# A change to a kernel

A Trainium2 kernel in Tile for eight cores. Each change is traced through the code before it is run; then its result is given, and at the end why.

## The inputs

From the reference program:

~~~python
kernel_name = 'mk_adj_resnorm_d1_adj_r2_60206b'
_drawn_inputs = setup_float32
def setup_float32(seed: int=0):
    np.random.seed(seed)
    _w = jnp.asarray
    def _rec_inputs():
        import jax
        import jax.numpy as jnp
        _gk = jax.random.key(0)
        x = 7.22e-05 + 1 * jax.random.normal(jax.random.fold_in(_gk, 1), (128, 128, 256), jnp.float32)
        _a = jax.random.bernoulli(jax.random.fold_in(_gk, 2), 0.125, (128, 128, 128))
        _a = jnp.logical_or(_a, jnp.swapaxes(_a, -1, -2))
        _a = jnp.logical_or(_a, jnp.eye(128, dtype=bool))
        _af = _a.astype(jnp.float32)
        _af = _af * jax.random.uniform(jax.random.fold_in(_gk, 3), (128, 128, 128), jnp.float32, 0.05, 1)
        adj = _af
        return (x, adj)
    x, adj = _rec_inputs()
    def _L0_gnn_setup():
        import jax, jax.numpy as jnp
        import numpy as np
        EPS_LN = 1e-05
        def hypergraph_conv(x, adj, W, b):
            N, C, _ = adj.shape
            H = (adj != 0).astype(x.dtype)
            w = adj.reshape(N, -1)[:, :C]
            xw = jnp.einsum('ncd,hd->nch', x, W)
            Dn = jnp.einsum('nce,ne->nc', H, w)
            Dn = jnp.where(Dn > 0, 1.0 / Dn, 0.0)
            Be = H.sum(axis=1)
            Be = jnp.where(Be > 0, 1.0 / Be, 0.0)
            m = Be[:, :, None] * jnp.einsum('nce,nch->neh', H, xw)
            out = Dn[:, :, None] * jnp.einsum('nce,neh->nch', H, m)
            return out + b
        def layer_norm(x, g, b):
            mu = jnp.mean(x, axis=-1, keepdims=True)
            var = jnp.var(x, axis=-1, keepdims=True)
            return (x - mu) * jax.lax.rsqrt(var + EPS_LN) * g + b
        key = jax.random.key(0)
        ks = jax.random.split(key, 4)
        N, C, Din, Dh, Dout = (16, 512, 256, 512, 256)
        x = jax.random.normal(ks[0], (N, C, Din), dtype=jnp.float32)
        adj = jax.random.uniform(ks[1], (N, C, C), dtype=jnp.float32, minval=0.1, maxval=1.0)
        W1 = jax.random.normal(ks[2], (Dh, Din), dtype=jnp.float32) * (1.0 / np.sqrt(Din))
        b1 = jnp.zeros((Dh,), dtype=jnp.float32)
        gamma = jnp.ones((Dh,), dtype=jnp.float32)
        beta = jnp.zeros((Dh,), dtype=jnp.float32)
        W2 = jax.random.normal(ks[3], (Dout, Dh), dtype=jnp.float32) * (1.0 / np.sqrt(Dh))
        b2 = jnp.zeros((Dout,), dtype=jnp.float32)
        return {'x': x, 'adj': adj, 'W1': W1, 'b1': b1, 'gamma': gamma, 'beta': beta, 'W2': W2, 'b2': b2}
    _L0_gnn_all = _L0_gnn_setup()
    _L0_gnn_in = {k: v for k, v in _L0_gnn_all.items() if k in ('W1', 'b1', 'gamma', 'beta', 'W2', 'b2')}
    del _L0_gnn_all
    return {'x': x, 'adj': adj, 'L0_gnn_W1': _L0_gnn_in['W1'], 'L0_gnn_b1': _L0_gnn_in['b1'], 'L0_gnn_gamma': _L0_gnn_in['gamma'], 'L0_gnn_beta': _L0_gnn_in['beta'], 'L0_gnn_W2': _L0_gnn_in['W2'], 'L0_gnn_b2': _L0_gnn_in['b2']}
def setup_float32(seed=0):
    import zlib
    import numpy as np
    out = dict(_drawn_inputs(seed))
    spreads = {'L0_gnn_b1': (0.0, 0.1),
     'L0_gnn_gamma': (1.0, 0.2),
     'L0_gnn_beta': (0.0, 0.1),
     'L0_gnn_b2': (0.0, 0.545)}
    factors = {}
    for name, (base, spread) in spreads.items():
        noise = np.random.default_rng([zlib.crc32(name.encode()), seed]).standard_normal(out[name].shape)
        drawn = base * np.exp(spread * noise) if base else spread * noise
        out[name] = jnp.asarray(drawn.astype(out[name].dtype))
    for name, factor in factors.items():
        out[name] = (out[name] * factor).astype(out[name].dtype)
    return out
def setup_inputs():
    return {k: jnp.asarray(v).astype(jnp.bfloat16) for k, v in setup_float32(0).items()}
~~~

## The kernel

This version passes the check below. Lines that stand in the diff are not repeated here, as marked.

~~~python
from concourse import bass, mybir
from concourse.libnrt import ArmIdentity, get_dma_mask_from_physical
import contextlib
AF = mybir.ActivationFunctionType
ALU = mybir.AluOpType
BF = mybir.dt.bfloat16
F32 = mybir.dt.float32
ENG = mybir.EngineType
NCORE = 8
NG = 16
C = 128
D = 256
HID = 512
# ... lines 14 to 22 stand in the diff
    W1, b1 = ins["L0_gnn_W1"], ins["L0_gnn_b1"]
    gamma, beta = ins["L0_gnn_gamma"], ins["L0_gnn_beta"]
    W2, b2 = ins["L0_gnn_W2"], ins["L0_gnn_b2"]
    out = outs[0]
    is0 = nc.sync.partition_id() == 0
    with contextlib.ExitStack() as st:
# ... lines 29 to 38 stand in the diff
        prow = const.tile([12, 128], BF, name="prow")
        W1_sb = const.tile([128, 4, D], BF, name="W1_sb")
        W2_sb = const.tile([128, 2, HID], BF, name="W2_sb")
        b2row = const.tile([1, G, D], BF, name="b2row")
        def load(a, b):
            nc.sync.dma_start(out=adj_sb[:, a:b, :], in_=adj[a:b].rearrange("n c e -> c n e"))
            nc.sync.dma_start(out=x_sb[:, a:b, :], in_=x[a:b].rearrange("n c e -> c n e"))
        nc.scalar.dma_start(out=wrow[:], in_=adj[:, 0, :])
        nc.scalar.dma_start(out=prow[0:4, :], in_=gamma[:].rearrange("(b p) -> b p", p=128))
        nc.scalar.dma_start(out=prow[4:8, :], in_=beta[:].rearrange("(b p) -> b p", p=128))
        nc.scalar.dma_start(out=prow[8:12, :], in_=b1[:].rearrange("(b p) -> b p", p=128))
        for k in range(G):
            nc.scalar.dma_start(out=b2row[:, k, :], in_=b2[:].unsqueeze(0))
        load(0, 2)
        nc.sync.dma_start(out=W1_sb[:], in_=W1.rearrange("(b p) d -> p b d", p=128))
        load(2, 4)
        nc.sync.dma_start(out=W2_sb[:], in_=W2.rearrange("(b p) d -> p b d", p=128))
        load(4, 8)
        load(8, 16)
        ident = const.tile([128, 128], BF, name="ident")
        ident2 = const.tile([128, 128], BF, name="ident2")
        ones = const.tile([128, 128], BF, name="ones")
        twos = const.tile([128, 128], BF, name="twos")
        navg = const.tile([128, 128], BF, name="navg")
        epst = const.tile([128, 1], F32, name="epst")
        nc.vector.memset(epst[:], EPS)
        nc.vector.memset(ones[:], 1.0)
        nc.vector.memset(twos[:], 2.0)
        nc.vector.memset(navg[:], -1.0 / HID)
        warm = const.tile([128, 1], F32, name="warm")
        nc.scalar.activation(out=warm[:], in_=epst[:], func=AF.Sqrt)
        nc.gpsimd.affine_select(out=ident[:], in_=ones[:], compare_op=ALU.is_equal, fill=0.0,
# ... lines 71 to 79 stand in the diff
        W1T = const.tile([128, 2, HID], BF, name="W1T")
        W2T = const.tile([128, 4, D], BF, name="W2T")
        W2g = const.tile([128, 4, D], BF, name="W2g")
# ... lines 83 to 273 stand in the diff
        for k in range(256):
            a = ArmIdentity(k, n=256)
            _PHYS[(k // 128, int(a.logical) % 128)] = a
    return _PHYS[(node, logical % 128)]
def target(arm, r=0):
    lg = int(arm.logical)
    return _arm_of(int(arm) // 128, lg - lg % 8 + r)
def nmask(arm, r):
    src, dst = target(arm, r), target(arm, 0)
    return bin(get_dma_mask_from_physical(src.pa.phys, dst.pa.phys)).count("1")
~~~

## The check

Each version is built for the chip and then run in the instruction-level simulator with its race detector on. The run must end, and the outputs must be finite and agree with the reference within bounds. A version can fail by a data race, a semaphore race, a deadlock, NaN or inf, wrong values, a read of memory that it has not written, or a refusal by the build. The simulator fills memory that was never written with NaN and refuses most reads of bytes that still belong to an earlier tile. Tile gives a tile its slot at its first write; tiles of one tag take their slots in the order in which the code first writes them, while other ready work may be reordered; a deadlock over slots is found when the kernel is built.

## Change 1, to the kernel above

~~~diff
--- before.py
+++ after.py
@@ -14,9 +14,56 @@
 G = 2
 NGR = NG // G
 EPS = 1e-5
+PIECES = [(0, 1), (2, 3), (4, 5), (6,), (7,)]
 def input_shard_spec():
     axes = ("core_a", "core_b", "hbm")
     return {"x": (axes, None, None), "adj": (axes, None, None)}
+class Op:
+    def __init__(self, name, alts, deps, prio, opens=None, frees=None):
+        self.name, self.alts, self.deps, self.prio = name, alts, deps, prio
+        self.opens, self.frees = opens, frees
+        self.start = self.end = self.eng = None
+LAT = {"pe": 200, "act": 140, "dve": 130, "pool": 170, "load": 0}
+def plan(ops, banks, slack):
+    free = {"pe": 0, "act": 0, "dve": 0, "pool": 0, "load": 0}
+    slots = {k: [0] * n for k, n in banks.items()}
+    held = {}
+    left = list(ops)
+    order = []
+    while left:
+        cand = []
+        for op in left:
+            if any(d.end is None for d in op.deps):
+                continue
+            t = max([d.end + LAT[d.eng] if (d.eng, e0) != ("pe", "pe") else d.end
+                     for d in op.deps for e0 in [next(iter(op.alts))]] or [0])
+            if op.opens:
+                s = slots[op.opens[0]]
+                if not s:
+                    continue
+                t = max(t, min(s))
+            fins = {e: max(t, free[e]) + dur for e, (dur, _) in op.alts.items()}
+            e = min(fins, key=fins.get)
+            cand.append((max(t, free[e]), op.prio, e, op))
+        first = min(c[0] for c in cand)
+        best = None
+        for c in cand:
+            if c[0] <= first + slack and (best is None or c[1] < best[1]):
+                best = c
+        t, _, e, op = best
+        dur = op.alts[e][0]
+        op.eng, op.start, op.end = e, t, t + dur
+        free[e] = op.end
+        if op.opens:
+            s = slots[op.opens[0]]
+            s.remove(min(s))
+            held[op.opens[1]] = op.opens[0]
+        if op.frees:
+            slots[held.pop(op.frees)].append(op.end + LAT[e])
+        left.remove(op)
+        order.append(op)
+    order.sort(key=lambda o: o.start)
+    return order
 def kernel(tc, ins, outs):
     nc = tc.nc
     x, adj = ins["x"], ins["adj"]
@@ -29,10 +76,11 @@
         const = st.enter_context(tc.tile_pool(name="const", bufs=1))
         work = st.enter_context(tc.tile_pool(name="work", bufs=3))
         ps = st.enter_context(tc.tile_pool(name="ps", bufs=1, space=bass.MemoryType.PSUM))
-        recv = [const.tile([128, NCORE, G, D], BF, name=f"recv{g}") for g in range(NGR)]
+        recv = [const.tile([128, NCORE, G * len(p), D], BF, name=f"recv{k}") for k, p in enumerate(PIECES)]
+        osb = [const.tile([128, G * len(p), D], BF, name=f"osb{k}") for k, p in enumerate(PIECES)]
         cc = st.enter_context(tc.collective(
             replica_groups=[list(range(NCORE))],
-            shared_outs=[r[:] for r in recv], sems=NGR))
+            shared_outs=[r[:] for r in recv], sems=len(PIECES)))
         adj_sb = const.tile([128, NG, C], BF, name="adj_sb")
         x_sb = const.tile([128, NG, D], BF, name="x_sb")
         wrow = const.tile([NG, C], BF, name="wrow")
@@ -71,9 +119,7 @@
                                 base=0, pattern=[[-1, 128]], channel_multiplier=1)
         nc.gpsimd.affine_select(out=ident2[:], in_=twos[:], compare_op=ALU.is_equal, fill=0.0,
                                 base=0, pattern=[[-1, 128]], channel_multiplier=1)
-        BUFS = {"sa": 2, "pu": 3, "pz": 1, "py": 1, "pm": 1}
-        def bank(name):
-            return ps.tile([128, 512], F32, name=name, tag=name, bufs=BUFS[name])
+        BUFS = {"sa": 2, "pu": 2, "pz": 1, "py": 2, "pm": 1}
         pcol = const.tile([128, 12], F32, name="pcol")
         wcol = const.tile([128, NG], BF, name="wcol")
         gcol, becol, b1col = pcol[:, 0:4], pcol[:, 4:8], pcol[:, 8:12]
@@ -83,191 +129,340 @@
         W2c = const.tile([128, 4, D], BF, name="W2c")
         brep = const.tile([128, 4, 128], BF, name="brep")
         tbc = const.tile([128, D], F32, name="tbc")
-        def params():
-            pp = bank("pm")
-            nc.tensor.matmul(pp[:, 16:32], lhsT=wrow[:], rhs=ident[0:NG, 0:NG], start=True, stop=True)
-            nc.tensor.matmul(pp[:, 0:12], lhsT=prow[:], rhs=ident[0:12, 0:12], start=True, stop=True)
-            nc.vector.tensor_copy(out=wcol[:], in_=pp[:, 16:32])
-            nc.vector.tensor_copy(out=pcol[:], in_=pp[:, 0:12])
-        def weights1():
-            p = bank("pu")[:].bitcast(BF)
-            for db in range(2):
-                for hb in range(4):
-                    k = db * 4 + hb
-                    nc.tensor.transpose(p[:, k * 128:(k + 1) * 128],
-                                        W1_sb[:, hb, db * 128:(db + 1) * 128], ident[:])
-            nc.vector.tensor_copy(out=W1T[:].rearrange("p a b -> p (a b)"), in_=p)
-        def weights2():
-            p = bank("pz")[:].bitcast(BF)
-            for hb in range(4):
-                for ob in range(2):
-                    k = hb * 2 + ob
-                    nc.tensor.transpose(p[:, k * 128:(k + 1) * 128],
-                                        W2_sb[:, ob, hb * 128:(hb + 1) * 128], ident[:])
-            nc.vector.tensor_copy(out=W2T[:].rearrange("p a b -> p (a b)"), in_=p)
-            for hb in range(4):
-                nc.scalar.activation(out=W2g[:, hb, :], in_=p[:, hb * 256:(hb + 1) * 256], func=AF.Copy,
-                                     scale=gcol[:, hb:hb + 1])
-            nc.gpsimd.tensor_tensor(out=brep[:], in0=ones[:].unsqueeze(1).to_broadcast([128, 4, 128]),
-                                    in1=becol.unsqueeze(2).to_broadcast([128, 4, 128]), op=ALU.mult)
-            p = bank("py")
-            for hb in range(4):
-                nc.tensor.matmul(p[:, 0:256], lhsT=navg[:], rhs=W2g[:, hb, :], start=hb == 0, stop=hb == 3)
-            for hb in range(4):
-                nc.tensor.matmul(p[:, 256:512], lhsT=brep[:, hb, :], rhs=W2T[:, hb, :], start=hb == 0, stop=hb == 3)
-            nc.vector.tensor_tensor(out=W2c[:], in0=p[:, 0:256].unsqueeze(1).to_broadcast([128, 4, D]), in1=W2g[:], op=ALU.add)
-            nc.vector.tensor_copy(out=tbc[:], in_=p[:, 256:512])
         T = {}
+        ops = []
+        def bank(tag, key):
+            T[key] = ps.tile([128, 512], F32, name=tag, tag=tag, bufs=BUFS[tag])
+            return T[key]
+        def sb(name, g, shape, dt=BF, bufs=NGR):
+            T[name, g] = work.tile(shape, dt, name=name, bufs=bufs)
+            return T[name, g]
         def gc(t):
             return t.rearrange("p (a b) -> p a b", a=G)
-        def stage_a(g):
+        def add(name, alts, deps, prio, opens=None, frees=None):
+            op = Op(name, alts, [d for d in deps if d], prio, opens, frees)
+            ops.append(op)
+            return op
+        def mm(n, cols):
+            return n * (27 if cols < 32 else cols * PECOL)
+        nop = (lambda: None)
+        def load_at(t):
+            op = Op("load", {"load": (0, nop)}, [], -1)
+            op.eng, op.start, op.end = "load", t, t
+            return op
+        def params():
+            key = ("pp", 0)
+            def e1():
+                pp = bank("pm", key)
+                nc.tensor.matmul(pp[:, 16:32], lhsT=wrow[:], rhs=ident[0:NG, 0:NG], start=True, stop=True)
+                nc.tensor.matmul(pp[:, 0:12], lhsT=prow[:], rhs=ident[0:12, 0:12], start=True, stop=True)
+            def e2():
+                nc.vector.tensor_copy(out=wcol[:], in_=T[key][:, 16:32])
+                nc.vector.tensor_copy(out=pcol[:], in_=T[key][:, 0:12])
+            a = add("pp", {"pe": (60, e1)}, [load_at(11500)], -5, opens=("pm", key))
+            return add("pcol", {"dve": (160, e2)}, [a], -5, frees=key)
+        def weights1():
+            key = ("w1", 0)
+            def e1():
+                p = bank("pu", key)[:].bitcast(BF)
+                for db in range(2):
+                    for hb in range(4):
+                        k = db * 4 + hb
+                        nc.tensor.transpose(p[:, k * 128:(k + 1) * 128],
+                                            W1_sb[:, hb, db * 128:(db + 1) * 128], ident[:])
+            def e2():
+                nc.vector.tensor_copy(out=W1T[:].rearrange("p a b -> p (a b)"), in_=T[key][:].bitcast(BF))
+            a = add("w1t", {"pe": (860, e1)}, [load_at(13200)], 5, opens=("pu", key))
+            return add("W1T", {"dve": (600, e2)}, [a], 5, frees=key)
+        def weights2(pc):
+            k1, k2 = ("w2", 0), ("w2b", 0)
+            def e1():
+                p = bank("pz", k1)[:].bitcast(BF)
+                for hb in range(4):
+                    for ob in range(2):
+                        k = hb * 2 + ob
+                        nc.tensor.transpose(p[:, k * 128:(k + 1) * 128],
+                                            W2_sb[:, ob, hb * 128:(hb + 1) * 128], ident[:])
+            def e2():
+                nc.vector.tensor_copy(out=W2T[:].rearrange("p a b -> p (a b)"), in_=T[k1][:].bitcast(BF))
+            def e3():
+                for hb in range(4):
+                    nc.scalar.activation(out=W2g[:, hb, :], in_=T[k1][:].bitcast(BF)[:, hb * 256:(hb + 1) * 256],
+                                         func=AF.Copy, scale=gcol[:, hb:hb + 1])
+            def e4():
+                nc.gpsimd.tensor_tensor(out=brep[:], in0=ones[:].unsqueeze(1).to_broadcast([128, 4, 128]),
+                                        in1=becol.unsqueeze(2).to_broadcast([128, 4, 128]), op=ALU.mult)
+            def e5():
+                p = bank("py", k2)
+                for hb in range(4):
+                    nc.tensor.matmul(p[:, 0:256], lhsT=navg[:], rhs=W2g[:, hb, :], start=hb == 0, stop=hb == 3)
+                for hb in range(4):
+                    nc.tensor.matmul(p[:, 256:512], lhsT=brep[:, hb, :], rhs=W2T[:, hb, :],
+                                     start=hb == 0, stop=hb == 3)
+            def e6():
+                nc.vector.tensor_tensor(out=W2c[:], in0=T[k2][:, 0:256].unsqueeze(1).to_broadcast([128, 4, D]),
+                                        in1=W2g[:], op=ALU.add)
+            def e7():
+                nc.vector.tensor_copy(out=tbc[:], in_=T[k2][:, 256:512])
+            a = add("w2t", {"pe": (860, e1)}, [load_at(15300)], 6, opens=("pz", k1))
+            b = add("W2T", {"dve": (600, e2)}, [a], 6)
+            c = add("W2g", {"act": (1432, e3)}, [a, b, pc], 6, frees=k1)
+            d = add("brep", {"pool": (1050, e4)}, [pc], 6)
+            e = add("w2m", {"pe": (1700, e5)}, [b, c, d], 6, opens=("py", k2))
+            f = add("tbc", {"dve": (331, e7)}, [e], 6)
+            return f, add("W2c", {"dve": (1132, e6)}, [e, f], 6, frees=k2)
+        def stage_a(g, pc):
             o = g * G
             s = slice(o, o + G)
-            H = work.tile([128, G, C], BF, name="H")
-            nc.vector.tensor_scalar(out=H[:], in0=adj_sb[:, s, :], scalar1=0.0, scalar2=None, op0=ALU.not_equal)
-            sa = bank("sa")
-            sah = sa[:, 0:128].bitcast(BF)
-            for i in range(G):
-                nc.tensor.transpose(sah[:, i * 128:(i + 1) * 128], H[:, i, :], ident[:])
-            for i in range(G):
-                nc.tensor.matmul(sa[:, 128 + i:129 + i], lhsT=H[:, i, :], rhs=ones[:, 0:1], start=True, stop=True)
-            HT = work.tile([128, G, C], BF, name="HT")
-            nc.vector.tensor_copy(out=HT[:], in_=gc(sah))
-            for i in range(G):
-                nc.tensor.matmul(sa[:, 128 + G + i:129 + G + i], lhsT=HT[:, i, :], rhs=wcol[:, o + i:o + i + 1],
-                                 start=True, stop=True)
-            val = work.tile([128, 2 * G], F32, name="val")
-            nc.vector.tensor_copy(out=val[:], in_=sa[:, 128:128 + 2 * G])
-            safe = work.tile([128, 2 * G], F32, name="safe")
-            nc.vector.scalar_tensor_tensor(out=safe[:], in0=val[:], scalar=0.0, in1=val[:], op0=ALU.is_le, op1=ALU.max)
-            rec = work.tile([128, 2 * G], F32, name="rec")
-            nc.vector.reciprocal(out=rec[:], in_=safe[:])
-            bd = work.tile([128, 2 * G], F32, name="bd")
-            nc.vector.scalar_tensor_tensor(out=bd[:], in0=val[:], scalar=0.0, in1=rec[:], op0=ALU.is_gt, op1=ALU.mult)
-            dg = work.tile([128, G, C], BF, name="dg")
-            nc.gpsimd.tensor_tensor(out=dg[:], in0=ident[:].unsqueeze(1).to_broadcast([128, G, C]),
-                                    in1=bd[:, G:2 * G].unsqueeze(2).to_broadcast([128, G, C]), op=ALU.mult)
-            for i in range(G):
-                nc.tensor.matmul(sa[:, 256 + i * 128:256 + (i + 1) * 128], lhsT=H[:, i, :], rhs=dg[:, i, :],
-                                 start=True, stop=True)
-            HD = work.tile([128, G, C], BF, name="HD")
-            nc.vector.tensor_tensor(out=HD[:], in0=gc(sa[:, 256:512]),
-                                    in1=bd[:, 0:G].unsqueeze(2).to_broadcast([128, G, C]), op=ALU.mult)
-            for i in range(G):
-                nc.tensor.matmul(sa[:, i * 128:(i + 1) * 128], lhsT=HT[:, i, :], rhs=HD[:, i, :], start=True, stop=True)
-            AT = work.tile([128, G, C], BF, name="AT", bufs=4)
-            nc.scalar.copy(out=AT[:], in_=gc(sa[:, 0:256]))
-            px = bank("pu")
-            for db in range(2):
-                for i in range(G):
-                    k = db * G + i
-                    nc.tensor.matmul(px[:, k * 128:(k + 1) * 128], lhsT=x_sb[:, o + i, db * 128:(db + 1) * 128],
-                                     rhs=AT[:, i, :], start=True, stop=True)
-            AX = work.tile([128, 2, G * C], BF, name="AX")
-            nc.scalar.copy(out=AX[:], in_=px[:].rearrange("p (a b) -> p a b", a=2))
-            T[g] = dict(AX=AX, AT=AT)
-        def stage_b(g):
-            AX = T[g]["AX"]
-            R = work.tile([128, 4, G * C], BF, name="R")
-            S = work.tile([128, 4, G * C], BF, name="S")
+            P = PA + g * 10
+            k = ("sa", g)
+            pk = ("px", g)
+            def eH():
+                nc.vector.tensor_scalar(out=sb("H", g, [128, G, C])[:], in0=adj_sb[:, s, :], scalar1=0.0, scalar2=None,
+                                        op0=ALU.not_equal)
+            def eT():
+                sa, H = bank("sa", k), T["H", g]
+                sah = sa[:, 0:128].bitcast(BF)
+                for i in range(G):
+                    nc.tensor.transpose(sah[:, i * 128:(i + 1) * 128], H[:, i, :], ident[:])
+                for i in range(G):
+                    nc.tensor.matmul(sa[:, 128 + i:129 + i], lhsT=H[:, i, :], rhs=ones[:, 0:1], start=True, stop=True)
+            def eHT():
+                nc.vector.tensor_copy(out=sb("HT", g, [128, G, C])[:], in_=gc(T[k][:, 0:128].bitcast(BF)))
+            def eD():
+                for i in range(G):
+                    nc.tensor.matmul(T[k][:, 128 + G + i:129 + G + i], lhsT=T["HT", g][:, i, :],
+                                     rhs=wcol[:, o + i:o + i + 1], start=True, stop=True)
+            def eval_():
+                nc.vector.tensor_copy(out=sb("val", g, [128, 2 * G], F32)[:], in_=T[k][:, 128:128 + 2 * G])
+            def esafe():
+                val = T["val", g]
+                nc.vector.scalar_tensor_tensor(out=sb("safe", g, [128, 2 * G], F32)[:], in0=val[:], scalar=0.0,
+                                               in1=val[:], op0=ALU.is_le, op1=ALU.max)
+            def erec():
+                nc.vector.reciprocal(out=sb("rec", g, [128, 2 * G], F32)[:], in_=T["safe", g][:])
+            def ebd():
+                nc.vector.scalar_tensor_tensor(out=sb("bd", g, [128, 2 * G], F32)[:], in0=T["val", g][:], scalar=0.0,
+                                               in1=T["rec", g][:], op0=ALU.is_gt, op1=ALU.mult)
+            def edg():
+                nc.gpsimd.tensor_tensor(out=sb("dg", g, [128, G, C])[:],
+                                        in0=ident[:].unsqueeze(1).to_broadcast([128, G, C]),
+                                        in1=T["bd", g][:, G:2 * G].unsqueeze(2).to_broadcast([128, G, C]), op=ALU.mult)
+            def edgv():
+                dg = sb("dg", g, [128, G, C])
+                for i in range(G):
+                    nc.vector.tensor_scalar(out=dg[:, i, :], in0=ident[:], scalar1=T["bd", g][:, G + i:G + i + 1],
+                                            scalar2=None, op0=ALU.mult)
+            def epd():
+                for i in range(G):
+                    nc.tensor.matmul(T[k][:, 256 + i * 128:256 + (i + 1) * 128], lhsT=T["H", g][:, i, :],
+                                     rhs=T["dg", g][:, i, :], start=True, stop=True)
+            def eHD():
+                nc.vector.tensor_tensor(out=sb("HD", g, [128, G, C])[:], in0=gc(T[k][:, 256:512]),
+                                        in1=T["bd", g][:, 0:G].unsqueeze(2).to_broadcast([128, G, C]), op=ALU.mult)
+            def eHDa():
+                HD = sb("HD", g, [128, G, C])
+                for i in range(G):
+                    nc.scalar.activation(out=HD[:, i, :], in_=T[k][:, 256 + i * 128:256 + (i + 1) * 128], func=AF.Copy,
+                                         scale=T["bd", g][:, i:i + 1])
+            def epg():
+                for i in range(G):
+                    nc.tensor.matmul(T[k][:, i * 128:(i + 1) * 128], lhsT=T["HT", g][:, i, :],
+                                     rhs=T["HD", g][:, i, :], start=True, stop=True)
+            def eAT():
+                nc.scalar.copy(out=sb("AT", g, [128, G, C])[:], in_=gc(T[k][:, 0:256]))
+            def eATv():
+                nc.vector.tensor_copy(out=sb("AT", g, [128, G, C])[:], in_=gc(T[k][:, 0:256]))
+            def epx():
+                px = bank("pu", pk)
+                for db in range(2):
+                    for i in range(G):
+                        q = db * G + i
+                        nc.tensor.matmul(px[:, q * 128:(q + 1) * 128], lhsT=x_sb[:, o + i, db * 128:(db + 1) * 128],
+                                         rhs=T["AT", g][:, i, :], start=True, stop=True)
+            def eAX():
+                nc.scalar.copy(out=sb("AX", g, [128, 2, G * C])[:], in_=T[pk][:].rearrange("p (a b) -> p a b", a=2))
+            def eAXv():
+                nc.vector.tensor_copy(out=sb("AX", g, [128, 2, G * C])[:], in_=T[pk][:].rearrange("p (a b) -> p a b", a=2))
+            H = add("H", {"dve": (135, eH)}, [load_at(ADJ_AT[g])], P)
+            t = add("T", {"pe": (mm(G, 128) + mm(G, 1), eT)}, [H], P, opens=("sa", k))
+            HT = add("HT", {"dve": (198, eHT)}, [t], P)
+            Dm = add("D", {"pe": (mm(G, 1), eD)}, [HT, pc], P)
+            v = add("val", {"dve": (70, eval_)}, [Dm], P)
+            sf = add("safe", {"dve": (75, esafe)}, [v], P)
+            rc = add("rec", {"dve": (95, erec)}, [sf], P)
+            bd = add("bd", {"dve": (75, ebd)}, [rc], P)
+            dg = add("dg", DGALT(edg, edgv), [bd], P)
+            pd = add("pd", {"pe": (mm(G, 128), epd)}, [dg], P)
+            HD = add("HD", {"dve": (335, eHD), "act": (500, eHDa)}, [pd], P)
+            pg = add("pg", {"pe": (mm(G, 128), epg)}, [HD], P)
+            AT = add("AT", {"act": (264, eAT), "dve": (332, eATv)}, [pg], P, frees=k)
+            px = add("px", {"pe": (mm(2 * G, 128), epx)}, [AT, load_at(X_AT[g])], P, opens=("pu", pk))
+            AX = add("AX", {"act": (478, eAX), "dve": (598, eAXv)}, [px], P, frees=pk)
+            return AT, AX
+        def stage_b(g, AX, w1):
+            P = PB + g * 10
+            Rs, Ss = [], []
             for h2 in range(2):
-                pu = bank("pu")
-                for j in range(2):
+                k = ("pu", g, h2)
+                def eu(k=k, h2=h2):
+                    pu = bank("pu", k)
+                    for j in range(2):
+                        hb = h2 * 2 + j
+                        for db in range(2):
+                            nc.tensor.matmul(pu[:, j * 256:(j + 1) * 256], lhsT=W1T[:, db, hb * 128:(hb + 1) * 128],
+                                             rhs=T["AX", g][:, db, :], start=db == 0, stop=db == 1)
+                def eR(j, k=k, h2=h2):
                     hb = h2 * 2 + j
-                    for db in range(2):
-                        nc.tensor.matmul(pu[:, j * 256:(j + 1) * 256], lhsT=W1T[:, db, hb * 128:(hb + 1) * 128],
-                                         rhs=AX[:, db, :], start=db == 0, stop=db == 1)
-                    nc.scalar.activation(out=R[:, hb, :], in_=pu[:, j * 256:(j + 1) * 256], func=AF.Relu,
+                    if hb == 0:
+                        sb("R", g, [128, 4, G * C])
+                        sb("S", g, [128, 4, G * C])
+                    nc.scalar.activation(out=T["R", g][:, hb, :], in_=T[k][:, j * 256:(j + 1) * 256], func=AF.Relu,
                                          bias=b1col[:, hb:hb + 1])
-                nc.gpsimd.tensor_tensor(out=S[:, h2 * 2:h2 * 2 + 2, :], in0=R[:, h2 * 2:h2 * 2 + 2, :],
-                                        in1=R[:, h2 * 2:h2 * 2 + 2, :], op=ALU.mult)
-            T[g].update(R=R, S=S)
-        def stage_c(g):
+                def eS(eng, h2=h2):
+                    R, S = T["R", g], T["S", g]
+                    q = slice(h2 * 2, h2 * 2 + 2)
+                    eng.tensor_tensor(out=S[:, q, :], in0=R[:, q, :], in1=R[:, q, :], op=ALU.mult)
+                u = add("u", {"pe": (mm(4, 256), eu)}, [AX, w1], P, opens=("pu", k))
+                r0 = add("R", {"act": (358, lambda f=eR: f(0))}, [u] + Rs[:1], P)
+                r1 = add("R", {"act": (358, lambda f=eR: f(1))}, [u, r0], P, frees=k)
+                sq = add("S", SALT(lambda f=eS: f(nc.gpsimd), lambda f=eS: f(nc.vector)), [r0, r1], P)
+                Rs += [r0, r1]
+                Ss.append(sq)
+            return Rs, Ss
+        def stage_c(g, AT, Rs, Ss, tb, w2):
             o = g * G
-            R, S, AT = T[g]["R"], T[g]["S"], T[g]["AT"]
-            pm = bank("pm")
-            for i in range(G):
+            P = PC + g * 10
+            piece = next(i for i, p in enumerate(PIECES) if g in p)
+            ob = (g - PIECES[piece][0]) * G
+            km, kz, ky = ("pm", g), ("pz", g), ("py", g)
+            def epm():
+                pm, R, S = bank("pm", km), T["R", g], T["S", g]
+                for src, c0 in ((R, 0), (S, G)):
+                    for i in range(G):
+                        for hb in range(4):
+                            nc.tensor.matmul(pm[:, c0 + i:c0 + i + 1], lhsT=src[:, hb, i * C:(i + 1) * C],
+                                             rhs=ones[:, 0:1], start=hb == 0, stop=hb == 3)
+            def em1():
+                nc.vector.tensor_copy(out=sb("m1", g, [128, G], F32)[:], in_=T[km][:, 0:G])
+            def emsq():
+                nc.vector.tensor_tensor(out=sb("msq", g, [128, G], F32)[:], in0=T["m1", g][:], in1=T["m1", g][:],
+                                        op=ALU.mult)
+            def ee2():
+                nc.vector.scalar_tensor_tensor(out=sb("e2", g, [128, G], F32)[:], in0=T[km][:, G:2 * G],
+                                               scalar=float(HID), in1=T["msq", g][:], op0=ALU.mult, op1=ALU.max)
+            def evar():
+                nc.vector.tensor_tensor(out=sb("var", g, [128, G], F32)[:], in0=T["e2", g][:], in1=T["msq", g][:],
+                                        op=ALU.subtract)
+            def esd():
+                nc.scalar.activation(out=sb("sd", g, [128, G], F32)[:], in_=T["var", g][:], func=AF.Sqrt,
+                                     bias=epst[:], scale=1.0 / (HID * HID))
+            def ers():
+                nc.vector.reciprocal(out=sb("rs", g, [128, G], F32)[:], in_=T["sd", g][:])
+            def ez(i):
+                if i == 0:
+                    bank("pz", kz)
                 for hb in range(4):
-                    nc.tensor.matmul(pm[:, i:i + 1], lhsT=R[:, hb, i * C:(i + 1) * C], rhs=ones[:, 0:1],
-                                     start=hb == 0, stop=hb == 3)
-            for i in range(G):
-                for hb in range(4):
-                    nc.tensor.matmul(pm[:, G + i:G + i + 1], lhsT=S[:, hb, i * C:(i + 1) * C], rhs=ones[:, 0:1],
-                                     start=hb == 0, stop=hb == 3)
-            m1 = work.tile([128, G], F32, name="m1")
-            nc.vector.tensor_copy(out=m1[:], in_=pm[:, 0:G])
-            msq = work.tile([128, G], F32, name="msq")
-            nc.vector.tensor_tensor(out=msq[:], in0=m1[:], in1=m1[:], op=ALU.mult)
-            e2 = work.tile([128, G], F32, name="e2")
-            nc.vector.scalar_tensor_tensor(out=e2[:], in0=pm[:, G:2 * G], scalar=float(HID), in1=msq[:],
-                                           op0=ALU.mult, op1=ALU.max)
-            var = work.tile([128, G], F32, name="var")
-            nc.vector.tensor_tensor(out=var[:], in0=e2[:], in1=msq[:], op=ALU.subtract)
-            sd = work.tile([128, G], F32, name="sd")
-            nc.scalar.activation(out=sd[:], in_=var[:], func=AF.Sqrt, bias=epst[:], scale=1.0 / (HID * HID))
-            rs = work.tile([128, G], F32, name="rs")
-            nc.vector.reciprocal(out=rs[:], in_=sd[:])
-            Z = work.tile([128, G, D], BF, name="Z")
-            pz = bank("pz")
-            for i in range(G):
-                for hb in range(4):
-                    nc.tensor.matmul(pz[:, i * 256:(i + 1) * 256], lhsT=R[:, hb, i * C:(i + 1) * C],
+                    nc.tensor.matmul(T[kz][:, i * 256:(i + 1) * 256], lhsT=T["R", g][:, hb, i * C:(i + 1) * C],
                                      rhs=W2c[:, hb, :], start=hb == 0, stop=hb == 3)
-            for i in range(G):
-                nc.vector.scalar_tensor_tensor(out=Z[:, i, :], in0=pz[:, i * 256:(i + 1) * 256],
-                                               scalar=rs[:, i:i + 1], in1=tbc[:], op0=ALU.mult, op1=ALU.add)
-            py = bank("py")
-            nc.tensor.matmul(py[:], lhsT=ident2[:], rhs=x_sb[:, o:o + G, :], start=True, stop=False)
-            nc.tensor.matmul(py[:], lhsT=ones[0:1, :], rhs=b2row[:], start=False, stop=False)
-            for i in range(G):
-                nc.tensor.matmul(py[:, i * 256:(i + 1) * 256], lhsT=AT[:, i, :], rhs=Z[:, i, :], start=False, stop=i == G - 1)
-            st6 = work.tile([128, G, 6], F32, name="st6")
-            mv = work.tile([128, G, 2], F32, name="mv")
-            for i in range(G):
-                nc.vector.bn_stats(out=st6[:, i, :], in_=py[:, i * 256:(i + 1) * 256])
-                nc.vector.bn_aggr(out=mv[:, i, :], in_=st6[:, i, :])
-            sd2 = work.tile([128, G], F32, name="sd2")
-            nc.scalar.activation(out=sd2[:], in_=mv[:, :, 1], func=AF.Sqrt, bias=epst[:])
-            rs2 = work.tile([128, G], F32, name="rs2")
-            nc.vector.reciprocal(out=rs2[:], in_=sd2[:])
-            nm = work.tile([128, G], F32, name="nm")
-            nc.vector.scalar_tensor_tensor(out=nm[:], in0=mv[:, :, 0], scalar=-1.0, in1=rs2[:], op0=ALU.mult, op1=ALU.mult)
-            O = work.tile([128, G, D], BF, name="O", bufs=4)
-            for i in range(G):
-                nc.scalar.activation(out=O[:, i, :], in_=py[:, i * 256:(i + 1) * 256], func=AF.Identity,
-                                     bias=nm[:, i:i + 1], scale=rs2[:, i:i + 1])
-            T[g]["O"] = O
+            def eZ(i):
+                if i == 0:
+                    sb("Z", g, [128, G, D])
+                nc.vector.scalar_tensor_tensor(out=T["Z", g][:, i, :], in0=T[kz][:, i * 256:(i + 1) * 256],
+                                               scalar=T["rs", g][:, i:i + 1], in1=tbc[:], op0=ALU.mult, op1=ALU.add)
+            def epre():
+                py = bank("py", ky)
+                nc.tensor.matmul(py[:], lhsT=ident2[:], rhs=x_sb[:, o:o + G, :], start=True, stop=False)
+                nc.tensor.matmul(py[:], lhsT=ones[0:1, :], rhs=b2row[:], start=False, stop=False)
+            def ey(i):
+                nc.tensor.matmul(T[ky][:, i * 256:(i + 1) * 256], lhsT=T["AT", g][:, i, :], rhs=T["Z", g][:, i, :],
+                                 start=False, stop=i == G - 1)
+            def ebn(i):
+                if i == 0:
+                    sb("st6", g, [128, G, 6], F32)
+                    sb("mv", g, [128, G, 2], F32)
+                nc.vector.bn_stats(out=T["st6", g][:, i, :], in_=T[ky][:, i * 256:(i + 1) * 256])
+            def eba():
+                for i in range(G):
+                    nc.vector.bn_aggr(out=T["mv", g][:, i, :], in_=T["st6", g][:, i, :])
+            def esd2():
+                nc.scalar.activation(out=sb("sd2", g, [128, G], F32)[:], in_=T["mv", g][:, :, 1], func=AF.Sqrt,
+                                     bias=epst[:])
+            def ers2():
+                nc.vector.reciprocal(out=sb("rs2", g, [128, G], F32)[:], in_=T["sd2", g][:])
+            def enm():
+                nc.vector.scalar_tensor_tensor(out=sb("nm", g, [128, G], F32)[:], in0=T["mv", g][:, :, 0], scalar=-1.0,
+                                               in1=T["rs2", g][:], op0=ALU.mult, op1=ALU.mult)
+            def eO(i):
+                nc.scalar.activation(out=osb[piece][:, ob + i, :], in_=T[ky][:, i * 256:(i + 1) * 256],
+                                     func=AF.Identity, bias=T["nm", g][:, i:i + 1], scale=T["rs2", g][:, i:i + 1])
+            def eOv(i):
+                nc.vector.tensor_scalar(out=osb[piece][:, ob + i, :], in0=T[ky][:, i * 256:(i + 1) * 256],
+                                        scalar1=T["rs2", g][:, i:i + 1], scalar2=T["nm", g][:, i:i + 1],
+                                        op0=ALU.mult, op1=ALU.add)
+            pm = add("pm", {"pe": (mm(8 * G, 1), epm)}, Rs + Ss, P, opens=("pm", km))
+            m1 = add("m1", {"dve": (70, em1)}, [pm], P)
+            ms = add("msq", {"dve": (70, emsq)}, [m1], P)
+            e2 = add("e2", {"dve": (70, ee2)}, [ms], P, frees=km)
+            va = add("var", {"dve": (70, evar)}, [e2], P)
+            sd = add("sd", {"act": (190, esd)}, [va], P)
+            rs = add("rs", {"dve": (80, ers)}, [sd], P)
+            z0 = add("z", {"pe": (mm(4, 256), lambda: ez(0))}, Rs + [w2], P, opens=("pz", kz))
+            z1 = add("z", {"pe": (mm(4, 256), lambda: ez(1))}, [z0], P)
+            Z0 = add("Z", {"dve": (396, lambda: eZ(0))}, [z1, rs, tb], P)
+            Z1 = add("Z", {"dve": (396, lambda: eZ(1))}, [z1, rs, tb, Z0], P, frees=kz)
+            pr = add("pre", {"pe": (mm(2, 512), epre)}, [z1], P, opens=("py", ky))
+            y0 = add("y", {"pe": (mm(1, 256), lambda: ey(0))}, [pr, Z0, AT], P)
+            y1 = add("y", {"pe": (mm(1, 256), lambda: ey(1))}, [y0, Z1], P)
+            b0 = add("bn", {"dve": (335, lambda: ebn(0))}, [y1], P)
+            b1 = add("bn", {"dve": (335, lambda: ebn(1))}, [y1, b0], P)
+            ba = add("ba", {"dve": (230, eba)}, [b0, b1], P)
+            s2 = add("sd2", {"act": (190, esd2)}, [ba], P)
+            r2 = add("rs2", {"dve": (80, ers2)}, [s2], P)
+            nm = add("nm", {"dve": (75, enm)}, [r2], P)
+            oo = {"act": (451, lambda: eO(0)), "dve": (460, lambda: eOv(0))}
+            o2 = {"act": (451, lambda: eO(1)), "dve": (460, lambda: eOv(1))}
+            if g < NGR - 1:
+                del oo["dve"], o2["dve"]
+            O0 = add("O", oo, [nm], P)
+            O1 = add("O", o2, [nm, O0] if g < NGR - 1 else [nm], P, frees=ky)
+            if g == PIECES[piece][-1]:
+                add("send", {"pool": (2000, lambda: send(piece))}, [O0, O1], PS + g * 10)
         outr = out.rearrange("(r n) c d -> c r n d", r=NCORE)
-        def send(g):
-            o, O = g * G, T[g]["O"]
+        def send(k):
+            o, n, O = PIECES[k][0] * G, G * len(PIECES[k]), osb[k]
             for arm in tc.SwitchCoreId([ENG.Pool], n=256):
                 rank = int(arm.logical) % 8
                 if rank == 0:
-                    cc.wait_entry_barrier(synchronizes=[recv[g][:]])
-                    cc.wait_inc(cc.sems[g], sum(nmask(arm, r) for r in range(1, 8)), acquire=[recv[g][:]])
+                    cc.wait_entry_barrier(synchronizes=[recv[k][:]])
+                    cc.wait_inc(cc.sems[k], sum(nmask(arm, r) for r in range(1, 8)), acquire=[recv[k][:]])
                 else:
                     dst = target(arm)
-                    cc.remote_dma(recv[g][:, rank], O[:], remote_sem=cc.sems[g], pid=dst.pa.pnc,
+                    cc.remote_dma(recv[k][:, rank], O[:], remote_sem=cc.sems[k], pid=dst.pa.pnc,
                                   routing_id=arm.pa.rid,
                                   dma_engine_mask=get_dma_mask_from_physical(arm.pa.phys, dst.pa.phys))
-            nc.sync.dma_start(out=outr[:, 0, o:o + G, :], in_=O[:], cond=is0)
+            nc.sync.dma_start(out=outr[:, 0, o:o + n, :], in_=O[:], cond=is0)
             for r in range(1, NCORE):
-                nc.sync.dma_start(out=outr[:, r, o:o + G, :], in_=recv[g][:, r], cond=is0)
-        params()
-        stage_a(0)
-        weights1()
-        stage_a(1)
-        weights2()
-        stage_b(0)
+                nc.sync.dma_start(out=outr[:, r, o:o + n, :], in_=recv[k][:, r], cond=is0)
+        PECOL = 0.513
+        PA, PB, PC, PS = 20, 10, 0, 0
+        ADJ_AT = [11400, 13300, 16000, 16000, 17500, 17500, 17500, 17500]
+        X_AT = [12400, 14200, 16700, 16700, 18500, 18500, 18500, 18500]
+        def SALT(p, v):
+            return {"pool": (1107, p), "dve": (340, v)}
+        def DGALT(p, v):
+            return {"pool": (569, p), "dve": (326, v)}
+        pc = params()
+        w1 = weights1()
+        tb, w2 = weights2(pc)
         for g in range(NGR):
-            stage_c(g)
-            if g + 1 < NGR:
-                stage_b(g + 1)
-            if g > 0:
-                send(g - 1)
-            if g + 2 < NGR:
-                stage_a(g + 2)
-        send(NGR - 1)
+            AT, AX = stage_a(g, pc)
+            Rs, Ss = stage_b(g, AX, w1)
+            stage_c(g, AT, Rs, Ss, tb, w2)
+        order = plan(ops, BUFS, 60)
+        with tc.manual_schedule(engines={ENG.PE, ENG.Activation, ENG.DVE, ENG.Pool}):
+            for op in order:
+                op.alts[op.eng][1]()
 _PHYS = {}
 def _arm_of(node, logical):
     if not _PHYS:
~~~

### Trace

1. The hunks in order.
 - Hunk 1 adds `PIECES` (five pieces covering groups 0..7), the class `Op` and the list scheduler `plan`, which is plain Python.
 - Hunk 2 makes five `recv{k}` tiles and five new `osb{k}` tiles, with `sems=len(PIECES)`.
 - Hunk 3 changes `BUFS`: `pu` 3 to 2, `py` 1 to 2. `bank` moves.
 - Hunk 4 turns the stages into closures registered as ops. Work tiles get `bufs=NGR`, O is written into `osb`, `send` works per piece, and the ops are emitted under `tc.manual_schedule` for PE, Activation, DVE and Pool.

2. PSUM space. The tags total 2+2+1+2+1 = 8 tiles of [128,512] fp32, each 2 KiB. The Trainium skill (PSUM) gives 8 banks of 2 KiB per partition, so the fit is exact, as it was with 2+3+1+1+1.

3. SBUF space. `recv` is 8·16·256·2 = 64 KiB in total, as before. `osb` is 16·512 = 8 KiB.
 - Work tiles per group: H, HT, dg, HD and AT at 512 B, AX 1024, R 2048, S 2048, Z 1024, which is 8704 B, plus about 0.6 KiB of small tiles. Times 8 this is near 74 KiB.
 - Adding adj 4, x 8 and the weights and constants of roughly 17 KiB gives about 175 KiB against roughly 208. It fits with a wide margin.

4. Is the emission order topological? `plan` takes `t` at or above `d.end` for every dependency and durations are positive, so `order.sort(key=lambda o: o.start)` puts each producer before its consumer. `load_at` ops are not in `ops` and carry preset ends. All `opens` ops run on `pe`, whose start times only grow, so first writes per tag come in planned order. A reopened slot has time `op.end + LAT[e]` of its freeing op, so the freeing op also precedes the opener in the code.

5. Does each `frees` name the last reader?
 - `sa`: HT, val, HD and pg all precede AT through dependencies.
 - `w2`: `W2g` depends on `b`. `w2b`: `W2c` depends on `tbc`.
 - `pm`: `e2` follows `m1`. `pz`: Z1 follows Z0. `pu`: the second R follows the first.
 - `py`: O1 follows O0 for g below 7. For g=7 the dependency is only `[nm]`, so O1 may come first or alongside. Group 7 has the worst priority of each stage, so it is naturally the last opener of `py`, and Tile releases by actual accessors in any case.

6. Can the planner or the slots lock? `pu` is opened by w1, px and u, and each is freed by a copy or Relu that needs only that bank. `sa` is freed by AT after a chain with no other bank. `pm` frees at e2. `pz` held by z frees at Z1, which needs `rs`, which needs only `pm`. `py` held by pre needs Z0 and Z1, which need nothing further opened. So candidates never run out, and one global topological order gives queues without a cycle.

7. Out-of-order frees in `pu`: could px(1) stay open while u of group 0 frees and the next opener takes that slot? The planner then counts one free slot, and the code has already emitted all accessors of that tile. Slots come from a free pool, so a first write there finds one released.

8. Closures. In `stage_b`, `eu` and `eR` bind `k=k, h2=h2`, and the lambdas bind `f=eR` and `f=eS`. In `stage_c`, `ez(0)`, `eZ(0)` and `ebn(0)` create the tiles; z1, Z1 and b1 depend on those. R and S are created at `hb == 0`; the h2=1 Relu depends on `Rs[:1]`. The `T` keys ("px",g), ("pu",g,h2), ("w2b",0) and the work names do not collide. `PECOL`, `SALT` and `DGALT` are set before the stages are called.

9. Is every part of `osb[piece]` written before `send`? `send` depends only on O0 and O1 of the piece's last group.
 - Piece 0: does O of group 0 come before O of group 1? Both are on ACT alone, since `del oo["dve"], o2["dve"]` holds for g<7. z(1) needs the single `pz` slot, freed by Z1(0). After that come two z ops of 4·256·0.513 = 525 each and two Z of 396, so nm(1) trails nm(0), and when both are ready priority 0 beats 10.
 - Piece (4,5) runs the same way, with priorities 40 and 50. Loads are equal within this pair and priorities grow with g, so R of the lower group is ready first.
 - Pieces (6,) and (7,) have one group, and both O ops are dependencies. The ordering rests on priority rather than on an edge, but it holds by the single `pz` slot.

10. Two readers of one PSUM bank. For g=7, O0 may be on ACT and O1 on DVE, both reading `py`. The Trainium skill (PSUM) says that ScalarE and VectorE reads of the same bank and quadrant collide. No `Op` edge orders them, but Tile orders same-bank pairs of two engines within a tensor, and `manual_schedule` fixes the order without removing semaphores as far as the printed lines show. The old `weights2` already read one bank from both engines without a hand-written wait.

11. Accumulation bits. z0 closes columns 0:256 before z1 starts on 256:512. `pre` is the only `start=True` on `py`, and y0 and y1 add with `start=False`, with no other group in that bank. In `epm` each one-column group closes before the next starts. In `sa`, pg overwrites finished columns after their readers. The sums are preserved.

12. Engine legality. GpSimd gets S, dg and brep, all in SBUF. `eHDa` reads PSUM on ACT with an fp32 [128,1] scale. `edgv` multiplies `ident` by `bd[:, G+i]`, equal to `edg`. `eOv` computes py·rs2+nm, the same as the Identity form. `eATv` and `eAXv` are copies on DVE. All are allowed.

13. Sends. For k=0: o=0, n=4, `recv[0][:, rank]` is [128,4,256] and `osb[0]` matches; the output slice is 0:4. For k=2: o=8, n=4. For k=4: o=14, n=2, ending at 16. Each piece has its own semaphore and one DMA per peer, so the sum of `nmask` stays right. `acquire=[recv[k][:]]` precedes the sync-queue reads. Pool on rank 0 blocks for peers, but peers never wait on rank 0's later Pool work.

14. Weighing. No certain fault was found. The riskiest new accesses are the early groups' `osb` writes against `send`, closed by the single `pz` slot and ACT-only O, and the last group's two `py` readers, closed by Tile's bank tracking. What remains is how `manual_schedule` treats `SwitchCoreId`, which the printed lines do not settle. The forecast is a pass.

Verdict before the run: it passes the check (chance of passing: 77 in 100).

### Result

The version passed the check.

## Why change 1 passed

A near version deadlocked:

~~~text
concourse.bass_interp.DeadlockException: Deadlock detected!
Tile H_283 (needed by I-284, InstTensorScalarPtr from kernel.py::221) is waiting for a slot of tag 'H' (without tag= or offset=, a tile's tag is its name) of pool 'work' (bufs=4); all of that tag's slots are held by H_238, H_247, H_274, H_281.
If the tiles on a line above must be live at the same time, raise bufs= for their tag or give some of them another tag.
Core 0, ins I-286, InstTensorScalarPtr from kernel.py::221 deadlocked waiting for instruction I-284, InstTensorScalarPtr from kernel.py::221 to start in instruction I-286
[cut]
~~~

From that version to this one:

~~~diff
--- before.py
+++ after.py
@@ -135,5 +135,5 @@
             T[key] = ps.tile([128, 512], F32, name=tag, tag=tag, bufs=BUFS[tag])
             return T[key]
-        def sb(name, g, shape, dt=BF, bufs=4):
+        def sb(name, g, shape, dt=BF, bufs=NGR):
             T[name, g] = work.tile(shape, dt, name=name, bufs=bufs)
             return T[name, g]
@@ -271,7 +271,7 @@
                                      rhs=T["HD", g][:, i, :], start=True, stop=True)
             def eAT():
-                nc.scalar.copy(out=sb("AT", g, [128, G, C], bufs=6)[:], in_=gc(T[k][:, 0:256]))
+                nc.scalar.copy(out=sb("AT", g, [128, G, C])[:], in_=gc(T[k][:, 0:256]))
             def eATv():
-                nc.vector.tensor_copy(out=sb("AT", g, [128, G, C], bufs=6)[:], in_=gc(T[k][:, 0:256]))
+                nc.vector.tensor_copy(out=sb("AT", g, [128, G, C])[:], in_=gc(T[k][:, 0:256]))
             def epx():
                 px = bank("pu", pk)
~~~

The easiest place to break was the `work` pool. `plan` counts slots only for the PSUM tags in `BUFS`; it never models `work` tiles. `tc.manual_schedule` then fixes each engine's order, so DVE may have to make `H` for a late group while earlier groups' `H` tiles still await their last reader, `epd` on PE. That `epd` needs `dg`, which comes from `bd` on DVE.

The line that closes this is `def sb(name, g, shape, dt=BF, bufs=NGR)`. With `NGR = NG // G = 8`, each group has its own slot of each tag, and each tag is made once per group, so no `work` tile ever waits for a slot. The AT tiles get 8 the same way.

The near version had `bufs=4`. Its message names tag `H` (bufs=4): H_283, needed by I-284, waits while H_238, H_247, H_274 and H_281 hold all four slots, and I-286 waits for I-284 to start. That the holders' releasing work sat behind I-284 in the DVE order is likely; the cut message does not show it. The deciding rule, that a tile whose tag's slots are all held waits for a release, comes from the message. In the earlier passing kernel no manual order was imposed and stages were written at most two groups ahead, with three `H` slots.

On a chip. No chip run of this version is shown, and a pass in the simulator leaves that open.

The trace in hindsight. The forecast was right. The deciding fact, `bufs=NGR`, is named in step 1 but weighed only as a space sum in step 3; the slot argument in steps 6 and 7 covers PSUM alone.

Step 6 is false: "one global topological order gives queues without a cycle"; the near version, emitted by the same `plan`, deadlocked on `H`. "needs only that bank" is false too: the second half's first Relu also waits on `Rs[:1]`. "which need nothing further opened" is false: Z needs `rs`, hence `pm`, while `pre` depends only on `z1`. "a chain with no other bank" is false as well: `D` in the `sa` chain waits for `pc`, whose `pp` opens `pm`.

Step 13's "Pool on rank 0 blocks for peers" is not true of `cc.wait_inc`, which by default holds no engine; later accesses to `recv[k]` wait.

Step 9's order was argued from priorities and the single `pz` slot, which does not itself say which group takes it first; without running `plan` that order was a guess. The pass settles, in the simulator, `send` order, the `py` readers and `SwitchCoreId` under `manual_schedule`.

To carry over. When a change fixes engine order from a planner that models only some pools, check every pool tag the planner leaves out: its `bufs` must cover all tiles that the fixed order can have live at once, as one slot per group does here.
